# A change to a kernel

A Trainium2 kernel in raw Bass. Each change is traced through the code before it is run; then its result is given, and at the end why.

## The inputs

From the reference program:

~~~python
kernel_name = 'mk_adj_seq_d2_adj_256_106f50'
~~~

The reference program's inputs, by name, type and shape:

~~~text
x: float32 [64, 256, 256]
adj: int32 [64, 256, 256]
L0_gnn_Wq: float32 [256, 256]
L0_gnn_bq: float32 [256]
L0_gnn_Wk: float32 [256, 256]
L0_gnn_bk: float32 [256]
L0_gnn_Wv: float32 [4, 256, 256]
L0_gnn_bv: float32 [4, 256]
L0_gnn_Wo: float32 [256, 256]
L0_gnn_bo: float32 [256]
L0_gnn_W1: float32 [256, 1024]
L0_gnn_b1: float32 [1024]
L0_gnn_W2: float32 [1024, 256]
L0_gnn_b2: float32 [256]
L0_gnn_g1: float32 [256]
L0_gnn_beta1: float32 [256]
L0_gnn_g2: float32 [256]
L0_gnn_beta2: float32 [256]
L1_gnn_Wq: float32 [256, 256]
L1_gnn_Wk: float32 [256, 256]
L1_gnn_Wv: float32 [256, 256]
L1_gnn_Wffn: float32 [256, 512]
L1_gnn_g1: float32 [256]
L1_gnn_b1: float32 [256]
L1_gnn_g2: float32 [256]
L1_gnn_b2: float32 [256]
~~~

## The kernel

This version passes the check below. Parts that the changes do not touch are left out, as marked.

~~~python
import concourse.bass as bass
from concourse import mybir
from contextlib import ExitStack
G, N, D = 64, 256, 256
H = 8
DH = D // H
FF = 1024
P = 128
NT = N // P
KT = D // P
FT = FF // P
GH = P // DH
NG = H // GH
PAIRS = H // 2
CH = 2
NCH = FT // CH
STK = 3 * DH
TALL = STK + 2
SHIFT = P
SLOTS = 3
# ... lines 21 to 23 left out
SCALE = float(DH) ** -0.5
# ... lines 25 to 36 left out
        self.sem, self.per = sem, per
    def at(self, graph, n=None):
        return graph * self.per + (self.per if n is None else n)
# ... lines 40 to 42 left out
    general = False
    opening = False
def ran(graph, back):
    if Path.general:
        return False
    return not isinstance(graph, int) or 0 <= graph - back < G
def slot(h):
    return h % GH * NG + h // GH
def turns(eng, body, between=None):
    def graphs(i):
        return [g if 0 <= g < G else None for g in range(i, i + STAGED)]
    for i in range(1 - STAGED, FIRST):
        body(*graphs(i))
        if between is not None and i == 1 - STAGED:
            between()
    with eng.Fori(FIRST, G - STAGED + 1) as i:
        body(*[i + s for s in range(STAGED)])
    for i in range(G - STAGED + 1, G):
        body(*graphs(i))
def build(nc, x, xT, adj, adjT, w):
    ctx = ExitStack()
    with ctx:
        out = w["out"]
        def sb(name, shape, dt=F32):
            return ctx.enter_context(nc.sbuf_tensor(name, shape, dt))
        def hilo(name, shape):
            return sb(name + "_hi", shape, F32R), sb(name + "_lo", shape, F32R)
        def sem(name):
            return ctx.enter_context(nc.semaphore(name))
        def sig(name, per=1):
            return Signal(sem(name), per)
# ... lines 74 to 79 left out
        bias_r = sb("bias_r", [SHIFT, 2 * D], F32R)
        bv_r, bo_r = bias_r[:, 0:D], bias_r[:, D:2 * D]
        fold_c = sb("fold_c", [P, 3, KT])
        bv0_c, b2_c, b2_n = fold_c[:, 0], fold_c[:, 1], fold_c[:, 2]
# ... lines 84 to 90 stand in the diff
        power = sb("power", [P, NT])
# ... lines 92 to 101 left out
        off_q = sb("off_q", [P, NT, N], BF16)
# ... lines 103 to 106 left out
        stack_r = sb("stack_r", [STK, 2, H, N], F32R)
        v_a = sb("v_a", [P, NT, 2, D])
        v_r = sb("v_r", [P, NT, D])
        mx_a = sb("mx_a", [P, NT, H])
        leaky_s = sb("leaky_s", [P, SLOTS, 2, NT, N])
        adj_q = sb("adj_q", [P, NT, N], I32)
# ... lines 113 to 118 stand in the diff
        masked_p = probs1, leaky_s[:, 1:3].rearrange("p s k t n -> p (s k) t n")
        att = sb("att", [P, NG, N])
# ... lines 121 to 136 left out
        pair = [ctx.enter_context(nc.psum_tensor(f"pair{s}", [P, 2, NT, N], F32)) for s in range(4)]
# ... lines 138 to 144 stand in the diff
        ld_xt, ld_xn, ld_adj_a = sig("ld_xt", 16), sig("ld_xn", 16), sig("ld_adj_a", 16)
        ld_adj_r = sig("ld_adj_r", 16)
        xt_hi_done, xt_split = sig("xt_hi_done"), sig("xt_split")
        rel1_done, off_done = sig("rel1_done"), sig("off_done")
        q_mm, v_mm = sig("q_mm", 2), sig("v_mm", 2)
        qk_hi_done, qk_split, v_done = sig("qk_hi_done", 2), sig("qk_split", 2), sig("v_done", 2)
        stacked_a = [sig(f"stacked_a{h}", 16 * 3) for h in range(GH)]
        sa_mm, mx_a_done, amt_mm = sig("sa_mm", PAIRS), sig("mx_a_done", PAIRS), sig("amt_mm")
# ... lines 153 to 158 stand in the diff
        LN_A, LN_M, LN_H, LN_O = range(4)
        ln_stats = [sig(n + "_stats", 2) for n in ln]
        ln_mv = [sig(n + "_mv", 2) for n in ln]
        ln_var = [sig(n + "_var") for n in ln]
        ln_rstd = [sig(n + "_rstd") for n in ln]
        ln_mid = [sig(n + "_mid", 2) for n in ln]
        ln_done = [sig(n + "_done", 2) for n in ln]
        x1t_mm, x1t_hi_done, x1t_split = sig("x1t_mm"), sig("x1t_hi_done"), sig("x1t_split")
        up_mm, act_done, act_hi_done, act_split = (sig("up_mm", NCH), sig("act_done", NCH),
                                                   sig("act_hi_done", NCH), sig("act_split", NCH))
        down_mm, down_part, res_m_done = sig("down_mm"), sig("down_part", NCH - 1), sig("res_m_done")
        x2t_mm, x2t_hi_done, x2t_split = sig("x2t_mm"), sig("x2t_hi_done"), sig("x2t_split")
        rq_mm, rv_mm = sig("rq_mm", 2), sig("rv_mm")
        rqk_hi_done, rqk_split, rv_done = sig("rqk_hi_done", 2), sig("rqk_split", 2), sig("rv_done")
# ... lines 173 to 178 stand in the diff
        ffn_mm, ffn_part, x2k_done, stored = sig("ffn_mm"), sig("ffn_part"), sig("x2k_done"), sig("stored", 16)
# ... lines 180 to 185 left out
        path = Path
        pool_ready = sem("pool_ready")
        ready = sem("ready")
        STAGES = 4
        w_hi_done, w_split = sem("w_hi_done"), sem("w_split")
# ... lines 191 to 202 left out
        FIRST_W = 2
        FOLD_W = 2, 3, 4
        n_pieces = len(pieces)
# ... lines 206 to 268 left out
            def weights(first, last):
                for i in range(first, last):
                    if i >= STAGES:
                        sp.wait_ge(w_split, i - STAGES + 1)
                    if FOLD_W[0] <= i - STAGES <= FOLD_W[-1]:
                        sp.wait_ge(f_mm, 1)
                    src = pieces[i][0]
                    sp.dma_start(staged(i, src), src).then_inc(w_loaded[i % STAGES], 16)
# ... lines 277 to 309 left out
        def _(pool):
            nc.gpsimd.memset(ident[:], 0.0).then_inc(pool_ready, 1)
            nc.gpsimd.memset(ones[:], 1.0).then_inc(pool_ready, 1)
            nc.gpsimd.memset(power[:], -0.5).then_inc(pool_ready, 1)
# ... lines 314 to 320 stand in the diff
                                    base=0, pattern=[[-1, P]], channel_multiplier=1).then_inc(pool_ready, 1)
# ... lines 322 to 327 left out
            def masked(p):
                g, q = p // 2, p % 2
# ... lines 330 to 335 stand in the diff
                return last
            def further_masks(graph):
                i = graph - G
                pool.wait_ge(pv1_mm.sem, pv1_mm.at(graph))
                for k in range(TERMS):
                    pool.wait_ge(x_masked.sem, x_masked.at(i, k + 1))
                    for g in range(NG):
                        if k or g:
                            pool.wait_ge(x_pv.sem, x_pv.at(i, k * NG + g))
                        for h in range(GH):
# ... lines 346 to 356 stand in the diff
                    low(act_lo[:, 1], act[:, 1], act_hi[:, 1]).then_inc(act_split.sem, 1)
# ... lines 358 to 360 left out
                    low(act_lo[:, 0], act[:, 0], act_hi[:, 0]).then_inc(act_split.sem, 1)
                if g3 is not None:
# ... lines 363 to 369 stand in the diff
                if g1 is not None:
                    pool.wait_ge(ln_mv[LN_M].sem, ln_mv[LN_M].at(g1))
# ... lines 372 to 375 left out
                    masked(0).then_inc(probs1_done.sem, 1)
# ... lines 377 to 383 stand in the diff
                    pool.wait_ge(probs_a.sem, probs_a.at(g2, 3))
# ... lines 385 to 406 left out
        def _(act_e):
            def weights(first, last):
                for i in range(first, last):
                    src, hi, lo = pieces[i]
                    act_e.wait_ge(w_loaded[i % STAGES], 16 * (i // STAGES + 1))
# ... lines 412 to 418 stand in the diff
            act_e.wait_ge(f_mm, 1)
            nc.scalar.activation(b1_c, bank(B_X)[:, 0, 0:FT], ACT.Copy).then_inc(f_done, 1)
            nc.scalar.activation(wo_row, bank(B_X)[0:1, 1], ACT.Copy).then_inc(f_done, 1)
            def copy(dst, src):
                return nc.scalar.activation(dst, src, ACT.Copy)
# ... lines 424 to 432 left out
            def biased(t, b, col):
# ... lines 434 to 439 stand in the diff
                    last = nc.scalar.activation(act[:, c % SLOTS, f], bank(b)[:, f], ACT.Gelu, bias=b1_c[:, t:t + 1])
# ... lines 441 to 444 left out
            def body(g0, g1, g2, g3):
# ... lines 446 to 462 left out
                if g0 is not None:
                    act_e.wait_ge(low_r_done.sem, low_r_done.at(g0, 3))
# ... lines 465 to 470 stand in the diff
                    copy(probs[:, :, 3], pair[B_TN[3]][:]).then_inc(probs_r.sem, 1)
# ... lines 472 to 477 stand in the diff
                    exp_cols(1, B_AC[1]).then_inc(probs_a.sem, 1)
# ... lines 479 to 486 left out
                if g1 is not None:
# ... lines 488 to 490 left out
                    copy(qk_hi[:, 1], bank(B_LK)).then_inc(rqk_hi_done.sem, 1)
# ... lines 492 to 497 stand in the diff
                    act_e.wait_ge(sr_mm.sem, sr_mm.at(g1, 1))
                    low(0, B_RR[0]).then_inc(low_done.sem, 1)
# ... lines 500 to 510 stand in the diff
# ... lines 511 to 523 left out
                if g2 is not None:
                    act_e.wait_ge(x1t_mm.sem, x1t_mm.at(g2))
                    copy(x1t_hi[:], bank(B_X1T)).then_inc(x1t_hi_done.sem, 1)
# ... lines 527 to 532 stand in the diff
            with act_e.If(found > 0):
                path.general = True
                with act_e.Fori(0, G) as i:
# ... lines 536 to 540 left out
                    body(graph, None, None, None)
# ... lines 542 to 549 stand in the diff
                nc.vector.tensor_copy(selr[32 * r:32 * r + 32, :], ident[0:32, c0:c0 + H]).then_inc(ready, 1)
            nc.vector.tensor_copy(stack_a[STK:TALL, 1].rearrange("p h n -> p (h n)"),
                                  ones[STK:TALL, 0:1].broadcast_to([TALL - STK, H * N])).then_inc(ready, 1)
            def weights(first, last):
                for i in range(first, last):
                    src, hi, lo = pieces[i]
                    dve.wait_ge(w_hi_done, i + 1)
                    nc.vector.tensor_tensor(lo, staged(i, src), hi, ALU.subtract).then_inc(w_split, 1)
            def other_weights():
# ... lines 559 to 561 left out
                nc.vector.tensor_tensor(bias_f[:, 2 * D:], bias_f[:, 2 * D:], wo_row, ALU.add).then_inc(bias_done, 1)
                dve.wait_ge(bias_done, 2)
# ... lines 564 to 585 stand in the diff
# ... lines 586 to 608 left out
            def further_terms(attn):
                i = attn - G
                dve.wait_ge(probs1_done.sem, probs1_done.at(attn))
                for k in range(TERMS):
                    if k:
                        dve.wait_ge(x_pv.sem, x_pv.at(i, k * NG))
                    if k < 2:
                        dve.wait_ge(x_loaded.sem, x_loaded.at(i, 64 * (k + 1)))
                        row = x_row
                        nc.vector.tensor_tensor(act[:, 0], act[:, 0], act[:, 1], ALU.subtract).then_inc(x_diff.sem, 1)
                        nc.vector.tensor_tensor(row, row, x_row0, ALU.subtract).then_inc(x_diff.sem, 1)
                        dve.wait_ge(x_diff.sem, x_diff.at(i, 2 * k + 2))
                        nc.vector.tensor_copy(act_hi[:, 0], act[:, 0]).then_inc(x_high.sem, 1)
                        nc.vector.tensor_copy(x_shift[0:1, :], row).then_inc(x_high.sem, 1)
                        dve.wait_ge(x_high.sem, x_high.at(i, 2 * k + 2))
                        nc.vector.tensor_tensor(act_lo[:, 0], act[:, 0], act_hi[:, 0], ALU.subtract).then_inc(x_ready.sem, 1)
                        nc.vector.tensor_tensor(x_shift[32:33, :], row, x_shift[0:1, :], ALU.subtract).then_inc(x_ready.sem, 1)
                        dve.wait_ge(x_v.sem, x_v.at(i, k + 1))
                        nc.vector.tensor_copy(v_r[:], bank(B_X)).then_inc(x_vr.sem, 1)
                        nc.vector.tensor_scalar(rel1[:], adj_a[:], 2 + k, None, ALU.is_equal).then_inc(x_masked.sem, 1)
                    else:
                        dve.wait_ge(x_loaded.sem, x_loaded.at(i))
                        nc.vector.tensor_scalar(v_r[:, 0], v_a[:, 0, 0], -1.0, None, ALU.mult).then_inc(x_diff.sem, 1)
                        nc.vector.tensor_scalar(v_r[:, 1], v_a[:, 1, 0], -1.0, None, ALU.mult).then_inc(x_diff.sem, 1)
                        dve.wait_ge(x_diff.sem, x_diff.at(i))
                        nc.vector.tensor_tensor(v_r[:, 0], v_r[:, 0], x1[:, 0], ALU.subtract).then_inc(x_high.sem, 1)
                        dve.wait_ge(x_high.sem, x_high.at(i))
                        nc.vector.tensor_tensor(v_r[:, 1], v_r[:, 1], x1[:, 0], ALU.subtract).then_inc(x_vr.sem, 1)
                        nc.vector.tensor_scalar(rel1[:], adj_a[:], 0, None, ALU.is_lt).then_inc(x_mask_part.sem, 1)
                        dve.wait_ge(x_mask_part.sem, x_mask_part.at(i))
                        nc.vector.scalar_tensor_tensor(rel1[:], adj_a[:], 3, rel1[:], ALU.is_gt, ALU.add
                                                       ).then_inc(x_masked.sem, 1)
                dve.wait_ge(x_pv.sem, x_pv.at(i))
# ... lines 642 to 645 left out
            def lowest_row(p):
                return nc.vector.tensor_reduce(low_r[:, p], leaky_s[:, p % SLOTS], AX.X, ALU.max, negate=True)
# ... lines 648 to 653 stand in the diff
                                                          qk_hi[:, t, m], ALU.add, ALU.subtract)
# ... lines 655 to 660 left out
            def body(g0, g1, g2, g3):
# ... lines 662 to 667 stand in the diff
# ... lines 668 to 672 left out
                if g2 is not None:
# ... lines 674 to 691 stand in the diff
# ... lines 692 to 699 left out
                if g2 is not None and not path.general:
                    dve.wait_ge(rel1_done.sem, rel1_done.at(g2))
                    nc.vector.scalar_tensor_tensor(adj_a[:], adj_a[:], 0, rel1[:], ALU.is_equal, ALU.add,
                                                   accum_out=known[:]).then_inc(known_done.sem, 1)
                if g0 is not None:
# ... lines 705 to 710 stand in the diff
                    dve.wait_ge(rqk_hi_done.sem, rqk_hi_done.at(g1))
                    nc.vector.tensor_tensor(qk_lo[:, 1], bank(B_LK), qk_hi[:, 1], ALU.subtract).then_inc(rqk_split.sem, 1)
# ... lines 713 to 724 stand in the diff
                    centre(LN_O, bank(B_FFN), LG2, result)
                if g1 is not None:
# ... lines 727 to 743 stand in the diff
# ... lines 744 to 765 left out
# ... lines 766 to 772 stand in the diff
                    dve.wait_ge(ln_rstd[LN_O].sem, ln_rstd[LN_O].at(g0))
                    rescale(LN_O, result, lambda t: x2k[:, t])
                if g2 is not None:
# ... lines 776 to 782 stand in the diff
# ... lines 783 to 785 left out
                if g3 is not None:
                    if path.opening:
# ... lines 788 to 814 stand in the diff
# ... lines 815 to 828 left out
        def _(pe):
# ... lines 830 to 851 left out
            def values(b, g, v, pr, first, stop):
                for t in range(NT):
                    for h in range(GH):
                        last = mm(bank(b)[h * DH:(h + 1) * DH, g, :], v(t, g * GH + h), pr(h, t),
                                  start=first and t == 0, stop=stop and t == NT - 1, skip_group_check=True)
# ... lines 857 to 870 stand in the diff
                    for t in range(NT):
                        for c in range(NT):
# ... lines 873 to 881 stand in the diff
# ... lines 882 to 930 left out
            def row_products(b, xts, name):
                for t in range(NT):
                    last = products(bank(b)[:, t], lambda i, k: xts[i][:, k, t * P:(t + 1) * P], whole(W[name]), KT)
# ... lines 934 to 939 stand in the diff
# ... lines 940 to 948 left out
                    for g in range(NG):
# ... lines 950 to 956 stand in the diff
# ... lines 957 to 967 left out
            pe.wait_ge(w_split, FIRST_W)
# ... lines 969 to 987 stand in the diff
# ... lines 988 to 1000 left out
                if g2 is not None:
# ... lines 1002 to 1010 stand in the diff
# ... lines 1011 to 1015 left out
                    if ran(g2, 1):
                        pe.wait_ge(leaky_done.sem, leaky_done.at(g2 - 1))
# ... lines 1018 to 1060 stand in the diff
                    pe.wait_ge(act_split.sem, act_split.at(g2))
                    down(3)
                if g1 is not None:
                    if ran(g1, -2):
                        pe.wait_ge(ashift.sem, ashift.at(g1 + 2))
                    pe.wait_ge(probs_r.sem, probs_r.at(g1))
# ... lines 1067 to 1076 stand in the diff
                    transposed(B_HN, att).then_inc(hn_mm.sem, 1)
                if g2 is not None:
                    pe.wait_ge(ln_done[LN_M].sem, ln_done[LN_M].at(g2))
# ... lines 1080 to 1092 stand in the diff
                        pe.wait_ge(probs_a.sem, probs_a.at(g2 + 1, 3))
# ... lines 1094 to 1096 left out
                if g1 is not None:
                    if ran(g1, -2):
                        pe.wait_ge(probs_a.sem, probs_a.at(g1 + 2))
# ... lines 1100 to 1107 stand in the diff
                if g2 is not None:
# ... lines 1109 to 1115 stand in the diff
                    pe.wait_ge(probs1_done.sem, probs1_done.at(g3))
# ... lines 1117 to 1159 left out
~~~

## The check

Each version is built for the chip and then run in the instruction-level simulator with its race detector on. The run must end, and the outputs must be finite and agree with the reference within bounds. A version can fail by a data race, a semaphore race, a deadlock, NaN or inf, wrong values, a read of memory that it has not written, or a refusal by the build. The simulator fills memory that was never written with NaN and refuses most reads of bytes that still belong to an earlier tile.

## Change 1, to the kernel above

~~~diff
--- before.py
+++ after.py
@@ -84,7 +84,6 @@
         norm = sb("norm", [P, 8, D])
         G1, E1, G2, E2, LG1, LB1, LG2, LB2 = range(8)
         ident = sb("ident", [P, P])
-        identb = sb("identb", [P, P], BF16)
         ones = sb("ones", [P, P])
         onesr = sb("onesr", [SHIFT, P], F32R)
         selr = sb("selr", [SHIFT, H], F32R)
@@ -113,6 +112,11 @@
         low_r = sb("low_r", [P, PAIRS, 2, NT])
         den_r = sb("den_r", [P, NT, H])
         rden_r = sb("rden_r", [P, NT, H])
+        neg_m = sb("neg_m", [P, NT, H])
+        den_a = sb("den_a", [P, NT, H])
+        rden_t = sb("rden_t", [P, NT, H])
+        rows_a = sb("rows_a", [SHIFT, N], F32R)
+        spread = sb("spread", [SHIFT, NG, P], F32R)
         shift_a = sb("shift_a", [SHIFT, N], F32R)
         probs = sb("probs", [P, NG, GH, NT, N])
         probs1 = sb("probs1", [P, GH, NT, N])
@@ -138,7 +142,8 @@
         def bank(b):
             return pair[b // 2][:, b % 2]
         B_AO, B_ADEN, B_Q, B_K, B_WO, B_X1T, B_RV, B_HN = 2, 6, 7, 6, 1, 4, 4, 2
-        B_DN, B_N1T, B_FFN, B_AMT, B_X2T, B_LQ, B_LK, B_LV = 1, 1, 3, 4, 1, 4, 7, 7
+        B_N1T, B_DN, B_FFN, B_AMT, B_X2T, B_LQ, B_LK, B_LV = 1, 1, 3, 4, 1, 4, 7, 7
+        B_RT, B_BC = 4, 6
         B_X = 0
         B_V, B_UP = (5, 7), (4, 6, 1, 5)
         B_RR, B_TN, B_AR, B_AC = (0, 2, 1, 0), (0, 1, 1, 3), (3, 1, 2, 3), (2, 3, 2, 0)
@@ -153,6 +158,8 @@
         ashift_hi, ashift, ashifted = sig("ashift_hi"), sig("ashift"), sig("ashifted", 32)
         sta_mm, probs_a, probs1_done = sig("sta_mm", PAIRS), sig("probs_a", PAIRS), sig("probs1_done", PAIRS)
         pva_mm, pv1_mm = sig("pva_mm", NG), sig("pv1_mm", NG)
+        neg_a, den_done = sig("neg_a", PAIRS), sig("den_done", PAIRS)
+        rdt_mm, rd_hi, rd_split, bc_mm, bc_done = sig("rdt_mm"), sig("rd_hi"), sig("rd_split"), sig("bc_mm"), sig("bc_done")
         rden_a, att_a, att_hi_done, att_split = sig("rden_a"), sig("att_a"), sig("att_hi_done"), sig("att_split")
         wo_mm, res_a_done = sig("wo_mm"), sig("res_a_done")
         ln = ["ln_a", "ln_m", "ln_h", "ln_o"]
@@ -173,6 +180,7 @@
         stacked_r = [sig(f"stacked_r{h}", 16 * 3) for h in range(GH)]
         sr_mm, low_done, leaky_done, low_r_done = (sig("sr_mm", PAIRS), sig("low_done", PAIRS), sig("leaky_done", PAIRS),
                                                    sig("low_r_done", PAIRS))
+        masked_r = sig("masked_r", PAIRS)
         exp_r_done, turned_mm, probs_r = sig("exp_r_done", PAIRS), sig("turned_mm", PAIRS), sig("probs_r", PAIRS)
         pvr_mm, rden_done, att_r_done, heads_r = sig("pvr_mm"), sig("rden_done"), sig("att_r_done"), sig("heads_r")
         hn_mm, n1t_mm, n1t_hi_done, n1t_split = sig("hn_mm"), sig("n1t_mm"), sig("n1t_hi_done"), sig("n1t_split")
@@ -314,7 +322,7 @@
             nc.gpsimd.memset(eps[:], EPS).then_inc(pool_ready, 1)
             nc.gpsimd.memset(carrier[:], 0.0).then_inc(pool_ready, 1)
             nc.gpsimd.memset(lowest[:], float(NT * N)).then_inc(pool_ready, 1)
-            for tile in (bias_r, shift_a):
+            for tile in (bias_r, shift_a, rows_a):
                 nc.gpsimd.memset(tile[:].bitcast(F32), 0.0).then_inc(pool_ready, 1)
             pool.wait_ge(pool_ready, 6)
             nc.gpsimd.affine_select(out=ident[:], in_=ident[:], compare_op=ALU.not_equal, fill=1.0,
@@ -330,6 +338,10 @@
                 for h in range(2 * q, 2 * q + 2):
                     last = nc.gpsimd.tensor_tensor(masked_p[g][:, h], probs[:, g, h], rel1[:], ALU.mult)
                 return last
+            def without_edges(p):
+                for k in range(2):
+                    last = nc.gpsimd.tensor_tensor(leaky_s[:, p % SLOTS, k], leaky_s[:, p % SLOTS, k], off_q[:], ALU.add)
+                return last
             def residual():
                 for t in range(NT):
                     last = nc.gpsimd.tensor_tensor(x2k[:, t], x2[:, t], norm[:, LB2], ALU.add)
@@ -346,11 +358,24 @@
                             last = nc.gpsimd.tensor_tensor(probs1[:, h], probs[:, g, h], rel1[:], ALU.mult)
                         last.then_inc(x_probs.sem, 1)
             def body(g0, g1, g2, g3):
+                if g0 is not None:
+                    pool.wait_ge(leaky_done.sem, leaky_done.at(g0, 1))
+                    without_edges(0).then_inc(masked_r.sem, 1)
                 if g1 is not None:
                     pool.wait_ge(att_hi_done.sem, att_hi_done.at(g1))
                     low(att_lo[:], att[:], att_hi[:]).then_inc(att_split.sem, 1)
+                if g0 is not None:
+                    pool.wait_ge(leaky_done.sem, leaky_done.at(g0, 2))
+                    without_edges(1).then_inc(masked_r.sem, 1)
+                if g1 is not None:
                     pool.wait_ge(ln_mv[LN_A].sem, ln_mv[LN_A].at(g1))
                     make_rstd(LN_A, g1)
+                if g0 is not None:
+                    pool.wait_ge(leaky_done.sem, leaky_done.at(g0, 3))
+                    without_edges(2).then_inc(masked_r.sem, 1)
+                    pool.wait_ge(leaky_done.sem, leaky_done.at(g0))
+                    without_edges(3).then_inc(masked_r.sem, 1)
+                if g1 is not None:
                     pool.wait_ge(act_hi_done.sem, act_hi_done.at(g1, 1))
                     low(act_lo[:, 0], act[:, 0], act_hi[:, 0]).then_inc(act_split.sem, 1)
                     pool.wait_ge(act_hi_done.sem, act_hi_done.at(g1, 2))
@@ -363,7 +388,6 @@
                     pool.wait_ge(xt_hi_done.sem, xt_hi_done.at(g3))
                     low(xt_lo[:], xt[:], xt_hi[:]).then_inc(xt_split.sem, 1)
                 if g0 is not None:
-                    pool.wait_ge(ln_done[LN_M].sem, ln_done[LN_M].at(g0))
                     if ran(g0, 1):
                         pool.wait_ge(ln_done[LN_O].sem, ln_done[LN_O].at(g0 - 1))
                     residual().then_inc(x2k_done.sem, 1)
@@ -377,7 +401,6 @@
                 if g0 is not None:
                     pool.wait_ge(ln_mv[LN_H].sem, ln_mv[LN_H].at(g0))
                     make_rstd(LN_H, g0)
-                    pool.wait_ge(ln_done[LN_H].sem, ln_done[LN_H].at(g0))
                 if g2 is not None:
                     pool.wait_ge(probs_a.sem, probs_a.at(g2, 2))
                     masked(1).then_inc(probs1_done.sem, 1)
@@ -412,7 +435,6 @@
                     nc.scalar.activation(hi, staged(i, src), ACT.Copy).then_inc(w_hi_done, 1)
             def other_weights():
                 weights(FIRST_W, n_pieces)
-                act_e.wait_ge(w_split, n_pieces)
             weights(0, FIRST_W)
             act_e.wait_ge(f_loaded, 16 * N_FOLD)
             nc.scalar.activation(b2_n, b2_c, ACT.Copy, scale=-1.0).then_inc(f_neg, 1)
@@ -434,6 +456,13 @@
                 for m in range(NG):
                     last = nc.scalar.activation(qk_hi[:, t, m], bank(b)[:, m], ACT.Identity, bias=col[:, m:m + 1])
                 return last
+            def exp_sums(p, b):
+                for k in range(2):
+                    for t in range(NT):
+                        s = NG * p + k
+                        last = nc.scalar.activation(pair[b][:, k, t], pair[b][:, k, t], ACT.Exp, scale=SCALE,
+                                                    bias=neg_m[:, t, s:s + 1], accum_out=den_a[:, t, s:s + 1])
+                return last
             def gelu(c, b):
                 for f in range(CH):
                     t = CH * c + f
@@ -465,6 +494,16 @@
                     exp_rows(2).then_inc(exp_r_done.sem, 1)
                     act_e.wait_ge(low_r_done.sem, low_r_done.at(g0))
                     exp_rows(3).then_inc(exp_r_done.sem, 1)
+                if g2 is not None:
+                    act_e.wait_ge(neg_a.sem, neg_a.at(g2, 1))
+                    exp_sums(0, B_AR[0]).then_inc(den_done.sem, 1)
+                    act_e.wait_ge(neg_a.sem, neg_a.at(g2, 2))
+                    exp_sums(1, B_AR[1]).then_inc(den_done.sem, 1)
+                    act_e.wait_ge(neg_a.sem, neg_a.at(g2, 3))
+                    exp_sums(2, B_AR[2]).then_inc(den_done.sem, 1)
+                    act_e.wait_ge(neg_a.sem, neg_a.at(g2))
+                    exp_sums(3, B_AR[3]).then_inc(den_done.sem, 1)
+                if g0 is not None:
                     act_e.wait_ge(turned_mm.sem, turned_mm.at(g0, 3))
                     copy(probs[:, :, 2], pair[B_TN[2]][:]).then_inc(probs_r.sem, 1)
                     act_e.wait_ge(turned_mm.sem, turned_mm.at(g0))
@@ -472,6 +511,9 @@
                     act_e.wait_ge(pvr_mm.sem, pvr_mm.at(g0))
                     copy(att[:], bank(B_RV)).then_inc(att_r_done.sem, 1)
                 if g2 is not None:
+                    if path.opening:
+                        act_e.wait_ge(w_split, n_pieces)
+                        path.opening = False
                     act_e.wait_ge(sta_mm.sem, sta_mm.at(g2, 1))
                     exp_cols(0, B_AC[0]).then_inc(probs_a.sem, 1)
                     act_e.wait_ge(sta_mm.sem, sta_mm.at(g2, 2))
@@ -492,6 +534,9 @@
                 if g0 is not None:
                     act_e.wait_ge(n1t_mm.sem, n1t_mm.at(g0))
                     copy(n1t_hi[:], bank(B_N1T)).then_inc(n1t_hi_done.sem, 1)
+                if g2 is not None:
+                    act_e.wait_ge(bc_mm.sem, bc_mm.at(g2))
+                    copy(att[:], bank(B_BC)).then_inc(bc_done.sem, 1)
                 if g1 is not None:
                     act_e.wait_ge(rv_mm.sem, rv_mm.at(g1))
                     copy(v_r[:], bank(B_LV)).then_inc(rv_done.sem, 1)
@@ -500,11 +545,10 @@
                     act_e.wait_ge(sr_mm.sem, sr_mm.at(g1, 2))
                     low(1, B_RR[1]).then_inc(low_done.sem, 1)
                 if g3 is not None:
-                    act_e.wait_ge(q_mm.sem, q_mm.at(g3, 1))
                     if ran(g3, 2):
                         act_e.wait_ge(stacked_r[2].sem, stacked_r[2].at(g3 - 2))
-                    if ran(g3, 2):
                         act_e.wait_ge(stacked_r[3].sem, stacked_r[3].at(g3 - 2))
+                    act_e.wait_ge(q_mm.sem, q_mm.at(g3, 1))
                     biased(0, B_Q, bq_c).then_inc(qk_hi_done.sem, 1)
                 if g1 is not None:
                     act_e.wait_ge(low_r_done.sem, low_r_done.at(g1, 1))
@@ -527,6 +571,7 @@
                 if g3 is not None:
                     act_e.wait_ge(v_mm.sem, v_mm.at(g3))
                     copy(v_a[:, 1], bank(B_V[1])).then_inc(v_done.sem, 1)
+            path.opening = True
             turns(act_e, body, other_weights)
             act_e.wait_ge(flag_ready, 1)
             found = act_e.value_load(flag[0:1, 0:1], min_val=0, max_val=P)
@@ -542,8 +587,7 @@
                 path.general = False
         @block.vector
         def _(dve):
-            dve.wait_ge(pool_ready, 9)
-            nc.vector.tensor_copy(identb[:], ident[:]).then_inc(ready, 1)
+            dve.wait_ge(pool_ready, 10)
             nc.vector.tensor_copy(onesr[:], ones[0:SHIFT, :]).then_inc(ready, 1)
             for r in range(4):
                 c0 = 0 if r < 2 else 32
@@ -564,22 +608,26 @@
                 nc.vector.tensor_copy(bias_r[0:1, D:], bias_f[:, 2 * D:]).then_inc(bias_done, 1)
                 dve.wait_ge(bias_done, 3)
                 nc.vector.tensor_tensor(bias_r[32:33, D:], bias_f[:, 2 * D:], bias_r[0:1, D:], ALU.subtract).then_inc(bias_done, 1)
+                for r in range(4):
+                    c0 = 0 if r < 2 else 32
+                    for g in range(NG):
+                        nc.vector.tensor_copy(spread[32 * r:32 * r + 32, g].rearrange("p (h d) -> p h d", h=GH),
+                                              ident[0:32, c0 + g:c0 + H:NG].unsqueeze(2).broadcast_to([32, GH, DH]))
                 weights(FIRST_W, STAGES + FIRST_W)
             dve.wait_ge(c_loaded, 16 * N_CONST)
             nc.vector.tensor_tensor(bias_f[:, D:2 * D], bias_f[:, D:2 * D], bias_f[:, 0:D], ALU.subtract).then_inc(ready, 1)
             nc.vector.tensor_tensor(v_w[:, 1], v_w[:, 1], v_w[:, 0], ALU.subtract).then_inc(ready, 1)
-            dve.wait_ge(ready, 9)
+            dve.wait_ge(ready, 8)
             nc.vector.tensor_copy(bias_r[0:1, 0:D], bias_f[:, D:2 * D]).then_inc(ready, 1)
             for r in range(2):
                 nc.vector.tensor_copy(W["wv"][0][:, :, r * D:(r + 1) * D], v_w[:, r]).then_inc(ready, 1)
-            dve.wait_ge(ready, 12)
+            dve.wait_ge(ready, 11)
             nc.vector.tensor_tensor(bias_r[32:33, 0:D], bias_f[:, D:2 * D], bias_r[0:1, 0:D], ALU.subtract).then_inc(ready, 1)
             for r in range(2):
                 nc.vector.tensor_tensor(W["wv"][1][:, :, r * D:(r + 1) * D], v_w[:, r],
                                         W["wv"][0][:, :, r * D:(r + 1) * D], ALU.subtract).then_inc(ready, 1)
-            def last_weights():
+            def weights_done():
                 path.opening = False
-                weights(n_pieces - 1, n_pieces)
             weights(0, FIRST_W)
             def flat(ap):
                 return ap[:].rearrange("p a n -> p (a n)")
@@ -648,6 +696,13 @@
             def maximum(p, b):
                 return nc.vector.tensor_reduce(mx_a[:, :, p * NG:(p + 1) * NG].rearrange("p t h -> p h t"), pair[b][:],
                                                AX.X, ALU.max)
+            def negated(p):
+                cols = slice(p * NG, (p + 1) * NG)
+                return nc.vector.tensor_scalar(neg_m[:, :, cols], mx_a[:, :, cols], -SCALE, None, ALU.mult)
+            def two_rows(src, graph):
+                nc.vector.tensor_copy(rows_a[0:H, :], src).then_inc(rd_hi.sem, 1)
+                dve.wait_ge(rd_hi.sem, rd_hi.at(graph))
+                return nc.vector.tensor_tensor(rows_a[32:32 + H, :], src, rows_a[0:H, :], ALU.subtract)
             def biased_low(t, b, col):
                 for m in range(NG):
                     last = nc.vector.scalar_tensor_tensor(qk_lo[:, t, m], bank(b)[:, m], col[:, m:m + 1],
@@ -662,6 +717,9 @@
                 if g0 is not None:
                     dve.wait_ge(exp_r_done.sem, exp_r_done.at(g0))
                     nc.vector.reciprocal(rden_r[:], den_r[:]).then_inc(rden_done.sem, 1)
+                if g2 is not None:
+                    dve.wait_ge(den_done.sem, den_done.at(g2))
+                    nc.vector.reciprocal(rden_t[:], den_a[:]).then_inc(rden_a.sem, 1)
                 if g3 is not None:
                     dve.wait_ge(ld_xt.sem, ld_xt.at(g3))
                     nc.vector.tensor_copy(xt_hi[:], xt[:]).then_inc(xt_hi_done.sem, 1)
@@ -674,18 +732,18 @@
                     dve.wait_ge(ld_adj_a.sem, ld_adj_a.at(g2))
                     nc.vector.tensor_scalar(rel1[:], adj_a[:], 1, None, ALU.is_equal).then_inc(rel1_done.sem, 1)
                 if g1 is not None:
-                    dve.wait_ge(ln_mv[LN_M].sem, ln_mv[LN_M].at(g1))
                     if ran(g1, 1):
                         dve.wait_ge(x2k_done.sem, x2k_done.at(g1 - 1))
+                    dve.wait_ge(ln_mv[LN_M].sem, ln_mv[LN_M].at(g1))
                     centre(LN_M, res, G2, x2)
                     dve.wait_ge(ln_mid[LN_M].sem, ln_mid[LN_M].at(g1))
                     dve.wait_ge(ln_rstd[LN_M].sem, ln_rstd[LN_M].at(g1))
                     rescale(LN_M, x2, row(E2))
                 if g0 is not None:
+                    if ran(g0, 1):
+                        dve.wait_ge(stored.sem, stored.at(g0 - 1))
                     dve.wait_ge(hn_mm.sem, hn_mm.at(g0))
                     dve.wait_ge(rden_done.sem, rden_done.at(g0))
-                    if ran(g0, 1):
-                        dve.wait_ge(stored.sem, stored.at(g0 - 1))
                     per_head(B_HN).then_inc(heads_r.sem, 1)
                     dve.wait_ge(heads_r.sem, heads_r.at(g0))
                     statistics(LN_H, n1, g0)
@@ -705,6 +763,9 @@
                     dve.wait_ge(ln_mid[LN_H].sem, ln_mid[LN_H].at(g0))
                     dve.wait_ge(ln_rstd[LN_H].sem, ln_rstd[LN_H].at(g0))
                     rescale(LN_H, n1, row(LB1))
+                if g2 is not None:
+                    dve.wait_ge(rdt_mm.sem, rdt_mm.at(g2))
+                    two_rows(bank(B_RT)[0:H, 0, :], g2).then_inc(rd_split.sem, 1)
                 if g1 is not None:
                     dve.wait_ge(rqk_hi_done.sem, rqk_hi_done.at(g1, 1))
                     nc.vector.tensor_tensor(qk_lo[:, 0], bank(B_LQ), qk_hi[:, 0], ALU.subtract).then_inc(rqk_split.sem, 1)
@@ -713,12 +774,6 @@
                 if g0 is not None:
                     dve.wait_ge(n1t_hi_done.sem, n1t_hi_done.at(g0))
                     lo_part(n1t_lo, B_N1T, n1t_hi).then_inc(n1t_split.sem, 1)
-                if g2 is not None:
-                    dve.wait_ge(pva_mm.sem, pva_mm.at(g2))
-                    if path.general:
-                        further_terms(g2)
-                    nc.vector.reciprocal(att[:], bank(B_ADEN)).then_inc(rden_a.sem, 1)
-                if g0 is not None:
                     dve.wait_ge(ffn_mm.sem, ffn_mm.at(g0))
                     statistics(LN_O, bank(B_FFN), g0)
                     dve.wait_ge(ln_mv[LN_O].sem, ln_mv[LN_O].at(g0))
@@ -727,17 +782,19 @@
                     dve.wait_ge(low_done.sem, low_done.at(g1, 1))
                     leaky(0, B_RR[0]).then_inc(leaky_done.sem, 1)
                 if g2 is not None:
+                    dve.wait_ge(bc_done.sem, bc_done.at(g2))
                     dve.wait_ge(pv1_mm.sem, pv1_mm.at(g2))
-                    dve.wait_ge(rden_a.sem, rden_a.at(g2))
+                    if path.general:
+                        further_terms(g2)
                     nc.vector.tensor_tensor(att[:], bank(B_AO), att[:], ALU.mult).then_inc(att_a.sem, 1)
                     dve.wait_ge(att_a.sem, att_a.at(g2))
                     nc.vector.tensor_copy(att_hi[:], att[:]).then_inc(att_hi_done.sem, 1)
                 if g1 is not None:
-                    dve.wait_ge(leaky_done.sem, leaky_done.at(g1, 1))
+                    dve.wait_ge(masked_r.sem, masked_r.at(g1, 1))
                     lowest_row(0).then_inc(low_r_done.sem, 1)
                     dve.wait_ge(low_done.sem, low_done.at(g1, 2))
                     leaky(1, B_RR[1]).then_inc(leaky_done.sem, 1)
-                    dve.wait_ge(leaky_done.sem, leaky_done.at(g1, 2))
+                    dve.wait_ge(masked_r.sem, masked_r.at(g1, 2))
                     lowest_row(1).then_inc(low_r_done.sem, 1)
                 if g2 is not None:
                     dve.wait_ge(ld_xn.sem, ld_xn.at(g2))
@@ -766,7 +823,7 @@
                 if g1 is not None:
                     dve.wait_ge(low_done.sem, low_done.at(g1))
                     leaky(3, B_RR[3]).then_inc(leaky_done.sem, 1)
-                    dve.wait_ge(leaky_done.sem, leaky_done.at(g1, 3))
+                    dve.wait_ge(masked_r.sem, masked_r.at(g1, 3))
                     lowest_row(2).then_inc(low_r_done.sem, 1)
                 if g0 is not None:
                     dve.wait_ge(ln_mid[LN_O].sem, ln_mid[LN_O].at(g0))
@@ -776,7 +833,7 @@
                     dve.wait_ge(act_done.sem, act_done.at(g2, 1))
                     nc.vector.tensor_copy(act_hi[:, 0], act[:, 0]).then_inc(act_hi_done.sem, 1)
                 if g1 is not None:
-                    dve.wait_ge(leaky_done.sem, leaky_done.at(g1))
+                    dve.wait_ge(masked_r.sem, masked_r.at(g1))
                     lowest_row(3).then_inc(low_r_done.sem, 1)
                 if g2 is not None:
                     dve.wait_ge(act_done.sem, act_done.at(g2, 2))
@@ -788,27 +845,33 @@
                         other_weights()
                     dve.wait_ge(sa_mm.sem, sa_mm.at(g3, 1))
                     maximum(0, B_AR[0]).then_inc(mx_a_done.sem, 1)
+                    dve.wait_ge(mx_a_done.sem, mx_a_done.at(g3, 1))
+                    negated(0).then_inc(neg_a.sem, 1)
                     dve.wait_ge(sa_mm.sem, sa_mm.at(g3, 2))
                     maximum(1, B_AR[1]).then_inc(mx_a_done.sem, 1)
                     if path.opening:
-                        weights(STAGES + FIRST_W, n_pieces - 4)
+                        weights(STAGES + FIRST_W, n_pieces)
+                    dve.wait_ge(mx_a_done.sem, mx_a_done.at(g3, 2))
+                    negated(1).then_inc(neg_a.sem, 1)
                     dve.wait_ge(sa_mm.sem, sa_mm.at(g3, 3))
                     maximum(2, B_AR[2]).then_inc(mx_a_done.sem, 1)
-                if g2 is not None:
+                    dve.wait_ge(mx_a_done.sem, mx_a_done.at(g3, 3))
+                    negated(2).then_inc(neg_a.sem, 1)
+                if g2 is not None:
+                    dve.wait_ge(down_part.sem, down_part.at(g2, 1))
                     dve.wait_ge(act_done.sem, act_done.at(g2))
-                    dve.wait_ge(down_part.sem, down_part.at(g2, 1))
                     nc.vector.tensor_copy(act_hi[:, 0], act[:, 0]).then_inc(act_hi_done.sem, 1)
                 if g2 is not None and not path.general:
                     nc.vector.tensor_tensor(lowest[:], lowest[:], known[:], ALU.min).then_inc(lowest_done.sem, 1)
                 if g3 is not None:
                     dve.wait_ge(sa_mm.sem, sa_mm.at(g3))
                     maximum(3, B_AR[3]).then_inc(mx_a_done.sem, 1)
-                    if path.opening:
-                        weights(n_pieces - 4, n_pieces - 1)
+                    dve.wait_ge(mx_a_done.sem, mx_a_done.at(g3))
+                    negated(3).then_inc(neg_a.sem, 1)
                     dve.wait_ge(amt_mm.sem, amt_mm.at(g3))
                     shift(bank(B_AMT)[0:H, 0, :], shift_a, g3, ashift_hi, ashift)
             path.opening = True
-            turns(dve, body, last_weights)
+            turns(dve, body, weights_done)
             dve.wait_ge(lowest_done.sem, lowest_done.at(G - 1))
             nc.vector.tensor_scalar(bad[:], lowest[:], float(NT * N), None, ALU.is_lt).then_inc(bad_done, 1)
             dve.wait_ge(bad_mm, 1)
@@ -857,14 +920,19 @@
                 return last
             def plain(g):
                 return lambda h, t: probs[:, g, h, t]
-            def rows_sum(b, g):
-                return values(b, g, lambda t, h: ones[:, 0:DH], plain(g), g == 0, True)
-            def masked_rows(p, b):
+            def sums_turned(b):
+                for t in range(NT):
+                    last = nc.tensor.transpose(bank(b)[0:H, 0, t * P:(t + 1) * P], rden_t[:, t, :], ident[:])
+                return last
+            def sums_spread(b):
+                for g in range(NG):
+                    last = mm(bank(b)[:, g], spread[:, g], rows_a[:], start=True, stop=True)
+                return last
+            def second_rows(p, b):
                 for k, h in enumerate((p, p + GH)):
                     for t in range(NT):
-                        mm(pair[b][:, k, t], stack_r[:, 0, slot(h), t * P:(t + 1) * P], stack_r[:, 1, slot(h), :],
-                           start=t == 0, stop=False, skip_group_check=True)
-                    last = mm(pair[b][:, k], identb[:], off_q[:], start=False, stop=True, skip_group_check=True)
+                        last = mm(pair[b][:, k, t], stack_r[:, 0, slot(h), t * P:(t + 1) * P], stack_r[:, 1, slot(h), :],
+                                  start=t == 0, stop=True, skip_group_check=True)
                 return last
             def turn(p, b):
                 for k in range(2):
@@ -873,9 +941,8 @@
                             last = nc.tensor.transpose(pair[b][:, k, c, t * P:(t + 1) * P],
                                                        leaky_s[:, p % SLOTS, k, t, c * P:(c + 1) * P], ident[:])
                 return last
-            def both(g):
-                values(B_AO, g, lambda t, h: v_a[:, t, 0, h * DH:(h + 1) * DH], plain(g), g == 0, False)
-                return rows_sum(B_ADEN, g)
+            def plain_values(g):
+                return values(B_AO, g, lambda t, h: v_a[:, t, 0, h * DH:(h + 1) * DH], plain(g), g == 0, False)
             def one(g):
                 return values(B_AO, g, lambda t, h: v_a[:, t, 1, h * DH:(h + 1) * DH], lambda h, t: masked_p[g][:, h, t],
                               False, True)
@@ -934,6 +1001,7 @@
                 return last
             def further_values(graph):
                 i = graph - G
+                pe.wait_ge(bc_done.sem, bc_done.at(graph))
                 parts = (xt_hi, xt_lo)
                 wx = (act_hi, act_lo)
                 for k in range(TERMS):
@@ -950,7 +1018,7 @@
                         pe.wait_ge(x_probs.sem, x_probs.at(i, k * NG + g + 1))
                         values(B_AO, g, lambda t, h: v_r[:, t, h * DH:(h + 1) * DH], lambda h, t: probs1[:, h, t],
                                False, True).then_inc(x_pv.sem, 1)
-            pe.wait_ge(ready, 15)
+            pe.wait_ge(ready, 14)
             for i in FOLD_W:
                 pe.wait_ge(w_loaded[i % STAGES], 16 * (i // STAGES + 1))
             pe.wait_ge(f_loaded, 16 * N_FOLD)
@@ -969,19 +1037,19 @@
             def body(g0, g1, g2, g3):
                 if g1 is not None:
                     pe.wait_ge(stacked_r[1].sem, stacked_r[1].at(g1))
-                    masked_rows(1, B_RR[1]).then_inc(sr_mm.sem, 1)
-                if g3 is not None:
-                    pe.wait_ge(xt_split.sem, xt_split.at(g3))
+                    second_rows(1, B_RR[1]).then_inc(sr_mm.sem, 1)
+                if g3 is not None:
                     if ran(g3, 2):
                         pe.wait_ge(rv_done.sem, rv_done.at(g3 - 2))
+                    pe.wait_ge(xt_split.sem, xt_split.at(g3))
                     projection("wq", (xt_hi, xt_lo), B_Q).then_inc(q_mm.sem, 1)
                 if g1 is not None:
+                    if ran(g1, 1):
+                        pe.wait_ge(ln_mid[LN_O].sem, ln_mid[LN_O].at(g1 - 1))
                     if ran(g1, -1):
                         pe.wait_ge(att_a.sem, att_a.at(g1 + 1))
                     pe.wait_ge(stacked_r[2].sem, stacked_r[2].at(g1))
-                    if ran(g1, 1):
-                        pe.wait_ge(ln_mid[LN_O].sem, ln_mid[LN_O].at(g1 - 1))
-                    masked_rows(2, B_RR[2]).then_inc(sr_mm.sem, 1)
+                    second_rows(2, B_RR[2]).then_inc(sr_mm.sem, 1)
                 if g2 is not None:
                     pe.wait_ge(att_split.sem, att_split.at(g2))
                     out_projection(B_WO).then_inc(wo_mm.sem, 1)
@@ -1002,9 +1070,9 @@
                     pe.wait_ge(ln_done[LN_A].sem, ln_done[LN_A].at(g2))
                     transposed(B_X1T, x1).then_inc(x1t_mm.sem, 1)
                 if g1 is not None:
+                    pe.wait_ge(stacked_r[3].sem, stacked_r[3].at(g1))
                     pe.wait_ge(probs_r.sem, probs_r.at(g1, 1))
-                    pe.wait_ge(stacked_r[3].sem, stacked_r[3].at(g1))
-                    masked_rows(3, B_RR[3]).then_inc(sr_mm.sem, 1)
+                    second_rows(3, B_RR[3]).then_inc(sr_mm.sem, 1)
                     pe.wait_ge(leaky_done.sem, leaky_done.at(g1, 3))
                     turn(1, B_TN[1]).then_inc(turned_mm.sem, 1)
                 if g2 is not None:
@@ -1018,43 +1086,46 @@
                     up(2, B_UP[2]).then_inc(up_mm.sem, 1)
                     up(3, B_UP[3]).then_inc(up_mm.sem, 1)
                 if g3 is not None:
+                    if ran(g3, 1):
+                        pe.wait_ge(act_done.sem, act_done.at(g3 - 1, 2))
                     pe.wait_ge(stacked_a[0].sem, stacked_a[0].at(g3))
                     pe.wait_ge(v_done.sem, v_done.at(g3))
-                    if ran(g3, 1):
-                        pe.wait_ge(act_done.sem, act_done.at(g3 - 1, 2))
                     score_rows(0, B_AR[0]).then_inc(sa_mm.sem, 1)
                 if g2 is not None:
+                    pe.wait_ge(act_split.sem, act_split.at(g2, 1))
                     pe.wait_ge(act_done.sem, act_done.at(g2, 3))
-                    pe.wait_ge(act_split.sem, act_split.at(g2, 1))
                     down(0)
                 if g3 is not None:
-                    pe.wait_ge(stacked_a[1].sem, stacked_a[1].at(g3))
                     if ran(g3, 2):
                         pe.wait_ge(probs_r.sem, probs_r.at(g3 - 2, 2))
+                    pe.wait_ge(stacked_a[1].sem, stacked_a[1].at(g3))
                     score_rows(1, B_AR[1]).then_inc(sa_mm.sem, 1)
-                    pe.wait_ge(stacked_a[2].sem, stacked_a[2].at(g3))
                     if ran(g3, 1):
                         pe.wait_ge(act_done.sem, act_done.at(g3 - 1))
+                    pe.wait_ge(stacked_a[2].sem, stacked_a[2].at(g3))
                     score_rows(2, B_AR[2]).then_inc(sa_mm.sem, 1)
                 if g2 is not None:
                     pe.wait_ge(act_split.sem, act_split.at(g2, 2))
                     down(1)
                 if g3 is not None:
-                    pe.wait_ge(mx_a_done.sem, mx_a_done.at(g3, 1))
                     pe.wait_ge(stacked_a[3].sem, stacked_a[3].at(g3))
+                    pe.wait_ge(den_done.sem, den_done.at(g3, 1))
                     score_rows(3, B_AR[3]).then_inc(sa_mm.sem, 1)
                 if g2 is not None:
                     pe.wait_ge(act_split.sem, act_split.at(g2, 3))
                     down(2)
                 if g1 is not None:
                     if ran(g1, -2):
-                        pe.wait_ge(mx_a_done.sem, mx_a_done.at(g1 + 2, 2))
+                        pe.wait_ge(den_done.sem, den_done.at(g1 + 2, 2))
                     pe.wait_ge(exp_r_done.sem, exp_r_done.at(g1, 3))
                     turn(2, B_TN[2]).then_inc(turned_mm.sem, 1)
                 if g3 is not None:
+                    pe.wait_ge(den_done.sem, den_done.at(g3, 3))
                     pe.wait_ge(mx_a_done.sem, mx_a_done.at(g3))
                     maxima_turned(B_AMT).then_inc(amt_mm.sem, 1)
                 if g1 is not None:
+                    if ran(g1, -2):
+                        pe.wait_ge(den_done.sem, den_done.at(g1 + 2))
                     pe.wait_ge(exp_r_done.sem, exp_r_done.at(g1))
                     turn(3, B_TN[3]).then_inc(turned_mm.sem, 1)
                 if g2 is not None:
@@ -1067,10 +1138,11 @@
                     row_values(B_RV).then_inc(pvr_mm.sem, 1)
                     half_ffn((x2t_hi, x2t_lo), KT, True).then_inc(ffn_part.sem, 1)
                 if g3 is not None:
-                    pe.wait_ge(ashifted.sem, ashifted.at(g3))
                     if ran(g3, 2):
                         pe.wait_ge(att_r_done.sem, att_r_done.at(g3 - 2))
+                    pe.wait_ge(ashifted.sem, ashifted.at(g3))
                     score_cols(0, B_AC[0]).then_inc(sta_mm.sem, 1)
+                    pe.wait_ge(den_done.sem, den_done.at(g3))
                     score_cols(1, B_AC[1]).then_inc(sta_mm.sem, 1)
                 if g1 is not None:
                     pe.wait_ge(att_r_done.sem, att_r_done.at(g1))
@@ -1080,13 +1152,12 @@
                     transposed(B_X2T, x2).then_inc(x2t_mm.sem, 1)
                 if g3 is not None:
                     pe.wait_ge(probs_a.sem, probs_a.at(g3, 1))
+                    pe.wait_ge(rden_a.sem, rden_a.at(g3))
+                    sums_turned(B_RT).then_inc(rdt_mm.sem, 1)
+                    pe.wait_ge(rd_split.sem, rd_split.at(g3))
                     score_cols(2, B_AC[2]).then_inc(sta_mm.sem, 1)
                     pe.wait_ge(probs_a.sem, probs_a.at(g3, 2))
-                    if ran(g3, 2):
-                        pe.wait_ge(heads_r.sem, heads_r.at(g3 - 2))
-                    both(0).then_inc(pva_mm.sem, 1)
-                    if ran(g3, 1):
-                        pe.wait_ge(x2t_split.sem, x2t_split.at(g3 - 1))
+                    plain_values(0).then_inc(pva_mm.sem, 1)
                     score_cols(3, B_AC[3]).then_inc(sta_mm.sem, 1)
                 if g2 is not None:
                     if ran(g2, -1):
@@ -1100,8 +1171,9 @@
                     pe.wait_ge(ln_done[LN_H].sem, ln_done[LN_H].at(g1))
                     transposed(B_N1T, n1).then_inc(n1t_mm.sem, 1)
                 if g3 is not None:
+                    sums_spread(B_BC).then_inc(bc_mm.sem, 1)
                     pe.wait_ge(probs_a.sem, probs_a.at(g3))
-                    both(1).then_inc(pva_mm.sem, 1)
+                    plain_values(1).then_inc(pva_mm.sem, 1)
                 if g1 is not None:
                     pe.wait_ge(n1t_split.sem, n1t_split.at(g1))
                     half_ffn((n1t_hi, n1t_lo), 0, False).then_inc(ffn_mm.sem, 1)
@@ -1109,7 +1181,7 @@
                     pe.wait_ge(rqk_split.sem, rqk_split.at(g2))
                     row_products(B_LV, (x2t_hi, x2t_lo), "lv").then_inc(rv_mm.sem, 1)
                     pe.wait_ge(stacked_r[0].sem, stacked_r[0].at(g2))
-                    masked_rows(0, B_RR[0]).then_inc(sr_mm.sem, 1)
+                    second_rows(0, B_RR[0]).then_inc(sr_mm.sem, 1)
                 if g3 is not None:
                     pe.wait_ge(probs1_done.sem, probs1_done.at(g3, 2))
                     one(0).then_inc(pv1_mm.sem, 1)
~~~

### Trace

1. Hunks in order.
- `identb` goes. `neg_m`, `den_a`, `rden_t`, `rows_a` and `spread` come.
- `B_RT`=4 and `B_BC`=6 replace the use of `B_ADEN`=6.
- Eight semaphores come: `neg_a`, `den_done`, `rdt_mm`, `rd_hi`, `rd_split`, `bc_mm`, `bc_done`, `masked_r`.
- Pool gets one more memset, gets `without_edges`, and loses its waits on `ln_done[LN_M]` and `ln_done[LN_H]`.
- ACT gets `exp_sums` and the copy of `B_BC` into `att`, and its `w_split` wait moves.
- DVE builds `spread`, changes its `ready` counts, gets `negated` and `two_rows`, drops the reciprocal of `B_ADEN`, and finishes the weights earlier.
- PE replaces `masked_rows` by `second_rows`, adds `sums_turned` and `sums_spread`, and changes several waits.

2. Counts. The Pool memsets are ident, ones, power, eps, carrier, lowest (6), then `bias_r`, `shift_a`, `rows_a` (9), then the affine select (10). `dve.wait_ge(pool_ready, 10)` fits. `ready` counts onesr 1, selr 5, stack_a 6, then two subtractions 8; three more give 11 and three more 14. The waits 8, 11 and 14 match.

3. Space. Added per partition: 64+64+64+1024+1024 = 2240 bytes; removed: 256. The SBUF total is left out, and growth is about 2 KiB. Whether the semaphores suffice cannot be added up in full, but eight more is a small step.

4. Layout of the sums. `exp_sums` writes column `s = NG*p + k` for head p+GH*k, and `slot(h)` = h%4*2 + h//4 gives the same number. `sums_turned` puts slot s in partition s of bank 4. `spread[:, g]` has a one at row g+2h in column block h, and head 4g+h has slot 2h+g. For r=1 the ones sit at rows 32.., matching the low part at `rows_a[32:32+H]`. For r=2,3 the ident columns 32..39 over rows 0..31 are zero. The slice for g=1 is 1,3,5,7, four columns. Rows of `rows_a` never rewritten were zeroed by Pool. The result is 1/den in the layout of `att`.

5. Is `spread` ordered before PE reads it? Its copies carry no increment, but DVE executes them in its first body, and PE waits `rd_split`, which a later DVE instruction raises. The Trainium skill states that the VectorE queue is strict FIFO. The order closes through `rd_split`.

6. Operands. `two_rows` subtracts with one PSUM and one SBUF input, and `rd_hi` is waited between write and read. `exp_sums` writes fp32 PSUM in place from ACT. `without_edges` touches only SBUF on Pool, shapes [P,NT,N] both. `second_rows` starts with t=0 in each bank; t=1 finds clear bits in its own columns and overwrites.

7. Meaning of the mask. The offset used to enter before leaky; now it is added afterwards, to `leaky_s`. `off_q`'s values are left out; it marked excluded entries before, and unscaled by the slope it still pushes the same way. Unmasked entries get the same value.

8. `off_q` lifetime. Its writer is left out. Pool reads it after `leaky_done`. The next graph's offset was needed only at PE's `second_rows(0)` place, late in the body. DVE waits `masked_r.at(g1)` before `lowest_row(3)`, and ACT's `exp_rows(3)` follows through `low_r_done`. A write placed late in either stream is ordered; no printed line shows otherwise.

9. Slots. `leaky(3)` reuses slot 0; `lowest_row(0)` already waited `masked_r` 1. The exp and turn waits are as before.

10. PSUM. Row scores use pairs 3,1,2,3.
- `score_rows(3)` waits `den_done` 1.
- `turn(2)` in pair 1 waits 2.
- `maxima_turned` in bank 4 waits 3.
- `turn(3)` in pair 3 and `score_cols(1)` wait 4.
- `sums_turned` in bank 4 follows `probs_a` 1, so `exp_cols(0)` has read pair 2.
- `score_cols(2)` follows `rd_split`, so DVE has read bank 4.
- `sums_spread` in bank 6 follows `probs_a` 2, which released pair 3.

The next writers of bank 6 come after `att_a` or `att_split`, both behind `bc_done`.

11. Removed PE waits. `heads_r.at(g3-2)` protected bank 2: DVE does `per_head` before `two_rows` in the same body, so `rd_split` covers it. `x2t_split.at(g3-1)` protected bank 1: that split must precede the DVE wait on `rqk_hi_done`, and no printed line between `two_rows` and that wait makes it, so it lies in the gap before `two_rows`. Covered too.

12. Removed Pool waits. `residual` reads x2; `leaky_done.at(g0)` is raised by DVE after `rescale(LN_M)` of that graph. The `LN_H` wait had rstd reuse as its likely purpose; later `ln_mv[LN_O]` comes after `rescale(LN_H)` on DVE.

13. `att` reuse. ACT copies bank 6 after `n1t_mm.at(g0)`, which follows `hn_mm`, PE's read of the old `att`. The earlier graph's `att_split` was waited by PE before `bc_mm`. DVE multiplies after `bc_done` and `pv1_mm`.

14. Small buffers. `den_a`: DVE's reciprocal precedes the next `neg_a`, on which the next `exp_sums` waits. `neg_m` is rewritten after DVE waited all four `den_done`. `rden_t` is rewritten after `rdt_mm`; `rows_a` is rewritten after the next `rdt_mm`, behind the previous `bc_mm` on PE.

15. First trip, body(-3), graph 0 as g3. PE stops at `score_rows(3)` for `den_done` 1. ACT gives it only in body(-2), after `other_weights`. ACT's pieces need SP, and SP needs `w_split`. DVE runs `weights(STAGES + FIRST_W, n_pieces)` after `maximum(1)`, before `sa_mm` 3 and 4, so it does not stand behind PE. ACT no longer waits `w_split` inside `other_weights`, only before `exp_cols(0)`; `exp_sums` writes PSUM and `den_a` only. SP's call order is left out, so its last pieces cannot be placed; they would have to follow a late shift DMA to close a cycle.

16. `path.opening` is shared, but for ACT and DVE, which alone read it, each engine's block sets it True before its `turns`. ACT emits the wait once at g2=0 and clears it; DVE clears it after the first body.

17. Middle trip, body i. Pool body i+1 starts with `leaky_done` of graph i+1, from DVE body i. DVE waits `masked_r` 1 after `att_hi`; Pool needs only `leaky` 1. Pool then takes `att_hi`, `leaky` 2, the LN_A rstd, `leaky` 3 and 4, in an order DVE can feed. PE's `rd_split` wait needs DVE's LN_H part, hence `hn_mm` (issued earlier on PE) and the LN_H rstd, hence `masked(0)` on `probs_a` 1, already fed by `score_cols(0)`. No cycle appears. In the last trips absent graphs drop both sides of each pair.

18. General path. ACT and DVE run g3 then g2 of the same graph, so `den_done` is reached. `further_values` waits `bc_done`, and `further_terms` runs after `pv1_mm`.

19. Weighing: no printed line leads to a fault. The riskiest new access is Pool's read of `off_q` with the in-place add, closed by `masked_r` before `lowest_row`. The riskiest wait is `den_done` 1 in the first body, closed by the DVE weights moved ahead of `sa_mm` 3. The unseen SP order and `off_q` writer remain as doubt. The forecast is a pass.

Verdict before the run: it passes the check (chance of passing: 77 in 100).

### Result

The version passed the check.

## Why change 1 passed

A near version failed with a data race:

~~~text
PsumBankConflict: PSUM bank conflict (core 0): PE WRITE(pair3) and the earlier Activation WRITE(pair3) both use PSUM bank 6, partitions 0-31, and nothing orders them: the earlier instruction is Activation instruction #34 and engine PE is only synchronized with Activation instructions through #32.
Prior Instruction I-1050 : ACT Activation out=[dt.float32@pair3_set+256:[[1024, 128], [1, 256]], dt.float32@den_a_set+14:[[16, 128], [1, 1]]] in=[dt.float32@pair3_set+256:[[1024, 128], [1, 256]], dt.float32@neg_m_set+14:[[16, 128], [1, 1]], 0.1767766952966369, 0] func=ActivationFunctionType.Exp 
[cut]
~~~

From that version to this one:

~~~diff
--- before.py
+++ after.py
@@ -1143,6 +1143,5 @@
                     pe.wait_ge(ashifted.sem, ashifted.at(g3))
                     score_cols(0, B_AC[0]).then_inc(sta_mm.sem, 1)
-                    if path.general:
-                        pe.wait_ge(den_done.sem, den_done.at(g3))
+                    pe.wait_ge(den_done.sem, den_done.at(g3))
                     score_cols(1, B_AC[1]).then_inc(sta_mm.sem, 1)
                 if g1 is not None:
~~~

`exp_sums(3, B_AR[3])` works in place on pair 3, and `score_cols(1, B_AC[1])` overwrites pair 3. The line that holds them apart is `pe.wait_ge(den_done.sem, den_done.at(g3))` before `score_cols(1, ...)`.

The near version ran that wait only under `if path.general:`. In full trips the wait before `turn(3, ...)`, on `den_done.at(g1 + 2)`, names the same graph. In the first two trips, body(-3) and body(-2), g1 is None, so it is not emitted.

In the first trip PE's last wait on ACT before `score_cols(1)` is then `den_done.at(g3, 3)`, before `maxima_turned`. The message fits. `pair3_set+256` with `den_a_set+14` is t=1, s=6, hence p=3, k=0: the second activation of `exp_sums(3)`, #34. #32 is then the last of `exp_sums(2)`, which raises count 3. The PE instruction is not printed; it is likely `score_cols(1)`, the first later write to pair 3.

`ashifted` does not help: it follows the maxima, not the exponentials. The rule comes from the message and the PSUM page: PE and ACT accesses to one bank and quadrant need an order.

On a chip. No chip run of this version is shown, and a pass in the simulator leaves that open.

The trace in hindsight. The forecast was right. Step 10 decided it with "`turn(3)` in pair 3 and `score_cols(1)` wait 4". It did not add that the first of these waits vanishes while g1 is None, which makes the second necessary. The recounts hold: `ready` 8, 11, 14; `pool_ready` 10; 2240 bytes added, 256 removed; eight semaphores. Steps 3, 7, 8, 15 and 18 rest partly on left-out lines: the space total, the contents and writer of `off_q`, the order of SP's weight calls, and the general path. Step 12's purpose for the `LN_H` wait is a guess. In step 16, "each engine's block sets it True" is printed only for ACT and DVE. The pass settles these doubts for the simulator on the paths that the test takes.

To carry over. When a software-pipelined PE stream reuses a PSUM pair that ACT still rewrites, check the guard in the opening trips too, where a neighbour's wait under `g1 is not None` or `ran(...)` is not emitted.
